# A change to a kernel

A Trainium2 kernel in raw Bass. Each change is traced through the code before it is run; then its result is given, and at the end why.

## The inputs

From the reference program:

~~~python
kernel_name = 'mk_xattn_ffn_d1_seqx_r4_7a5432'
~~~

The reference program's inputs, by name, type and shape:

~~~text
x: float32 [32, 112, 256]
ctx_768: float32 [32, 375, 192]
L0_xattn_ln1_g: float32 [256]
L0_xattn_ln1_b: float32 [256]
L0_xattn_ln2_g: float32 [192]
L0_xattn_ln2_b: float32 [192]
L0_xattn_Wq: float32 [256, 256]
L0_xattn_bq: float32 [256]
L0_xattn_Wk: float32 [192, 256]
L0_xattn_bk: float32 [256]
L0_xattn_Wv: float32 [192, 256]
L0_xattn_bv: float32 [256]
L0_xattn_Wo: float32 [256, 256]
L0_xattn_bo: float32 [256]
L0_ffn_gate_w: float32 [8, 256]
L0_ffn_lb_bias: float32 [8]
L0_ffn_expert_gate_w: float32 [8, 128, 256]
L0_ffn_expert_up_w: float32 [8, 128, 256]
L0_ffn_expert_down_w: float32 [8, 256, 128]
L0_ffn_shared_gate_w: float32 [256, 256]
L0_ffn_shared_up_w: float32 [256, 256]
L0_ffn_shared_down_w: float32 [256, 256]
~~~

## The kernel

This version passes the check below. Parts that the changes do not touch are left out, as marked.

~~~python
from contextlib import ExitStack
import math
import concourse.bass as bass
from concourse import mybir
F32 = mybir.dt.float32
F32R = mybir.dt.float32r
BF16 = mybir.dt.bfloat16
I32 = mybir.dt.int32
ALU = mybir.AluOpType
ACT = mybir.ActivationFunctionType
AX = mybir.AxisListType
EPS = 1e-5
# ... lines 13 to 15 left out
TILE = 128
def attention_and_experts(nc, x, ctx_in, wq_t, wq, wk_t, wk, wv_t, wv, wo, g2_rows, columns, b2_columns,
# ... lines 18 to 20 left out
    B, T, D = x.shape
    K, DC = ctx_in.shape[1:]
    KT = 3
    KP = K // KT
    DT = D // 128
    FA = DC + 2
    FH = FA // 2
    E = lb_rows.shape[1]
    UNITS = down_t.shape[1]
    SHARED = UNITS - E
    BLOCK = GROUP * T
    NB = B // GROUP
    R = B * T
    NT = tile_ids.shape[1]
# ... lines 35 to 38 left out
    CHUNK = gate_up_t.shape[1] // CHUNKS
    RING = 16
    PAIRS = NT // 2
    MOST = (2 * R + E * (TILE - 1)) // TILE
    FIELD = 3
    QUAD = 4
    GATE_UP = DT * 2 * 128
    FIRST = 5
    INS = 5
# ... lines 48 to 53 left out
    assert E == 1 << FIELD and PAIRS % QUAD == 0
    assert T * GROUP == BLOCK and KP * KT == K and B == 32
# ... lines 56 to 59 left out
    with top:
        where = {}
        free = [FROM]
        def over(other, name, shape, dt=F32, skip=0):
            where[name] = where[other] + skip
            size = math.prod(shape[1:]) * (2 if dt is BF16 else 4)
            return nc.alloc_sbuf_tensor_at(name, shape, dt, offset=where[name]), where[name] + size
        def sb(name, shape, dt=F32):
            where[""] = free[0]
            tensor, end = over("", name, shape, dt)
            free[0] = -(-end // 32) * 32
            assert free[0] <= UPTO
# ... lines 72 to 76 left out
        def need(eng, s, n):
            if n > 0:
                eng.wait_ge(s, n)
        def valid(b):
            return 0 <= b < B
        def pair(p):
            return 0 <= p < PAIRS
# ... lines 84 to 88 left out
        ID = sb("identity", [128, 128])
        ER = sb("region_first", [128, E])
        BEFORE = sb("before", [128, E, E])
# ... lines 92 to 95 left out
        ONESB = sb("ones_bf", [T, T], BF16)
# ... lines 97 to 123 left out
        G2 = sb("g2_sb", [128, DC])
        WKA = sb("wk_aug", [128, DT, FA])
        WVA = sb("wv_aug", [128, DT, FA])
        G1S = sb("g1_scaled", [128, DT])
        TQ = sb("q_bias", [128, DT])
        A = sb("a_sb", [128, DT, FA])
        C = sb("c_sb", [FH, 2])
        VO = sb("vo_sb", [FH, 2, D])
        HALF = sb("minus_half", [128, 5])
        STG = sb("stage", [128, 2, CHUNK])
        ST = sb("stats", [128, 5, 6])
# ... lines 135 to 146 left out
        QT = sb("q_t", [FH, 2, 2, 2 * T])
# ... lines 148 to 150 left out
        CT = sb("context_t", [FH, 2, 2, T])
        sb("setup_and_plan", [128, DT * BLOCK])
        SEND = sb("send", [128, RING, SW])
# ... lines 154 to 173 left out
        TAB = sb("tile_words", [1, PAIRS // QUAD], I32)
        EVEN = sb("even_units", [1, PAIRS])
        PK = sb("tile_units", [1, PAIRS])
        PK2 = sb("tile_units2", [1, PAIRS // 2])
        PK4 = sb("tile_units4", [1, PAIRS // QUAD])
        DEST = sb("row_to", [128, DESTS, 2], I32)
        SECOND = sb("is_second", [128, 2, 2])
        DESTF = sb("row_to_f", [128, 2, 2])
        WQT, _ = over("setup_and_plan", "wq_t_sb", [128, DT, D])
        WKT, _ = over("setup_and_plan", "wk_t_sb", [128, DT, DC], skip=4 * DT * D)
        WVT, _ = over("x_norm_t", "wv_t_sb", [128, DT, DC])
        WQ, _ = over("stage", "wq_sb", [128, DT, D])
        WO, _ = over("stage", "wo_sb", [128, DT, D], skip=4 * CHUNK)
        WK, _ = over("x_norm", "wk_sb", [DC // 2, 2, D])
        WV, _ = over("x_norm", "wv_sb", [DC // 2, 2, D], skip=8 * D)
        SG, _ = over("stage", "silu", [128, 2, BLOCK])
        WDS, _ = over("stage", "down_shared", [128, SHARED, D])
        HF, end = over("g2_sb", "hidden", [128, 2, BLOCK])
        assert end <= where["g1_scaled"]
        HL00, _ = over("context_t", "hidden_lo", [128, BLOCK], F32R)
        HL01, _ = over("vo_sb", "hidden_lo1", [128, BLOCK], F32R)
        HH1, end = over("ctx_norm", "hidden_hi_odd", [128, 2, BLOCK], F32R)
        HL1, end = over("ctx_norm", "hidden_lo_odd", [128, 2, BLOCK], F32R, end - where["ctx_norm"])
        assert end <= where["x_norm"]
        def hh(n, u):
            return (HH0, HH1)[n % 2][:, u, :]
        def hl(n, u):
            return HL1[:, u, :] if n % 2 else (HL00, HL01)[u][:, :]
        EXPERT = E * D
        WDE, end = over("ctx_raw", "down_experts", [128, E, D])
        assert end + 12 * NT <= where["ctx_norm"]
        MINE, SKIP, WMT = (over("down_experts", name, [128, NT], skip=4 * EXPERT + 4 * a * NT)[0]
                           for a, name in enumerate(("tile_mine", "tile_skip", "tile_weight")))
        WDEX, end = over("x_norm", "down_experts_halves", [128, E, 2, D], F32R)
        assert 2 * D == GATE_UP
        assert end <= where["probs_t"]
        TH, end = over("probs_t", "tile_hidden", [TILE, 2, 2, TILE])
        assert end <= where["context_t"]
        TSG, _ = over("context_t", "tile_silu", [128, 2, 2, TILE])
        XT = [over(*b)[0] for b in
              [("ctx_norm", "tile0", [TILE, 2, SW], F32, 16 * BLOCK + 64), ("greater", "tile1", [TILE, 2, SW])] +
# ... lines 215 to 222 stand in the diff
                                    ("context_t", "tile_out3", [TILE, 2, D], F32, 16 * TILE),
                                    ("route", "tile_out4", [TILE, 2, D]))]
        assert where["tile_out2"] + 8 * D <= where["probs_t"] and where["tile_out3"] + 8 * D <= where["send"]
        THH, _ = over("send", "tile_hidden_t_hi", [128, 2, 2 * TILE], F32R, 96 * TILE)
        THL, end = over("send", "tile_hidden_t_lo", [128, 2, 2 * TILE], F32R, 112 * TILE)
        assert end <= where["send"] + 4 * RING * SW
        PAST, end = over("setup_and_plan", "past", [NT, NB, E])
        OH, end = over("setup_and_plan", "one_hot", [NT, NB, E], skip=end - where["setup_and_plan"])
        OFT, end = over("setup_and_plan", "of_tile_parts", [NT, 4, NB, E], skip=end - where["setup_and_plan"])
        DIAG, end = over("setup_and_plan", "tiles_diagonal", [NT, 4, NT], skip=end - where["setup_and_plan"])
        assert end <= where["send"]
        TCB, end = over("greater", "tiles_before", [T, NB - 2, E, E])
        assert end <= where["is_ahead"]
        assert 8 * GROUP * D <= 4 * (FIRST + 2) * BLOCK
        BACK = [over(*b)[0] for b in
                (("ctx_raw", "back0", [T, GROUP, 2, D]),
                 ("xn_t_all", "back1", [T, GROUP, 2, D]),
                 ("xn_t_all", "back2", [T, GROUP, 2, D], F32, 4 * B * T))]
        def tiles_through(n):
            return min((2 * BLOCK * (n + 1) + E * (TILE - 1)) // TILE, MOST)
        def pairs_through(n):
            return -(-tiles_through(n) // 2)
        def width(p):
            return min(2, MOST - 2 * p)
        x2t_ps = ps("x2t_ps", [128, 2, 512])
        s_ps = ps("s_ps", [128, 512])
        pt_ps = ps("pt_ps", [128, 512])
        ct_ps = ps("ct_ps", [128, 512])
        o_ps = ps("o_ps", [128, 512])
        tr_ps = ps("tr_ps", [128, 512])
        q_ps = ps("q_ps", [128, 512])
        LOGITS = 2 * 2 * T
        TOTALS = tr_ps[:, 0:2 * E]
        SPREAD = tr_ps[:, 0:4 * NT].rearrange("p (a n) -> p a n", n=NT)
        g_ps = x2t_ps
        u_ps = (s_ps, pt_ps)
        d_ps = (ct_ps, o_ps)
        ht_ps = (tr_ps, q_ps)
        def sums_ps(n):
            return ht_ps if n in (FIRST - 1, NB - 1) else d_ps
# ... lines 263 to 354 left out
        tile_full = [sem(f"tile_full{j}") for j in range(INS)]
        tt_done = sem("tile_t_done")
        tthi_ready = sem("tile_t_hi_ready")
        ttlo_ready = sem("tile_t_lo_ready")
        tg_done = sem("tile_gate_up_done")
        tsilu_ready = sem("tile_silu_ready")
# ... lines 361 to 397 left out
        def sent_of(j, pairs):
            return sum(16 * width(p) for p in range(j, pairs, OUTS))
        def loaded(p):
            return sum(16 * width(q) for q in range(p % INS, p + 1, INS))
# ... lines 402 to 418 left out
        def _(sp):
# ... lines 420 to 433 left out
            def step(i):
# ... lines 435 to 450 left out
                if 0 <= i < E:
                    sp.dma_start(token_rows[i * R:i * R + TILE, :], SEND[:, RING - 1, :]).then_inc(zeroed, 16)
# ... lines 453 to 466 left out
            def load(p):
                rows = [nc.values_load(TROW[0:1, 2 * p + k:2 * p + k + 1], engines=(sp.engine,), min_val=0,
                                       max_val=E * R - TILE,
                                       skip_runtime_bounds_check_because="a tile lies within the regions")
                        for k in range(width(p))]
                if p == 2:
                    sp.wait_ge(d_done, FIRST - 1)
                need(sp, tt_done, p - INS + 1)
                need(sp, destf_ready, p - INS + 1)
                for k in range(width(p)):
                    sp.dma_start(XT[p % INS][:, k, :], token_rows[bass.ds(rows[k], TILE), :])\
                        .then_inc(tile_full[p % INS], 16)
# ... lines 479 to 499 left out
            for p in range(PAIRS):
# ... lines 501 to 513 left out
            for j in range(OUTS):
                sp.wait_ge(ty_sent[j], sent_of(j, PAIRS))
            sp.wait_ge(stored, 16 * (NB + 1))
        @block.gpsimd
        def _(pool):
            nc.gpsimd.memset(ID[:, :], 0.0).then_inc(cleared, 1)
# ... lines 520 to 525 left out
            nc.gpsimd.affine_select(out=ID[:, :], in_=ID[:, :], compare_op=ALU.not_equal, fill=1.0, base=0,
# ... lines 527 to 532 left out
            def send(b, both):
# ... lines 534 to 542 left out
            def lower(n):
                pool.wait_ge(xhi_ready, n + 1)
                need(pool, xlo_ready, n)
                nc.gpsimd.tensor_tensor(XSL[:, n % 2, :, :], XNT[:, :, n * BLOCK:(n + 1) * BLOCK],
                                        XSH[:, n % 2, :, :].bitcast(F32), ALU.subtract).then_inc(xlo_ready, 1)
            def step(i):
# ... lines 549 to 554 left out
                if valid(i + 3):
                    for b in sends(i):
                        send(b, (0,))
# ... lines 558 to 564 left out
                if 0 <= i < CHUNKS:
                    pool.wait_ge(whi_ready, i + 1)
                    n = CHUNK // 128
                    nc.gpsimd.tensor_tensor(GUL[:, i * n:(i + 1) * n, :],
                                            STG[:, i % 2, :].rearrange("p (a b) -> p a b", b=128),
                                            GUH[:, i * n:(i + 1) * n, :].bitcast(F32),
                                            ALU.subtract).then_inc(wlo_ready, 1)
                for b in sends(i):
                    send(b, (1,) if valid(i + 3) else (0, 1))
# ... lines 574 to 578 left out
            def scatter(p):
                pool.wait_ge(ty_ready, min(2 * (p + 1), MOST))
                pool.wait_ge(dest_ready, p + 1)
                for k in range(width(p)):
# ... lines 583 to 586 left out
            for p in range(PAIRS):
                scatter(p)
        @block.vector
        def _(dve):
# ... lines 591 to 695 left out
            def place(s):
# ... lines 697 to 714 left out
                nc.vector.tensor_tensor(SLOT[:, blk, 1], CSUM[:, :], CMAX[:, :], ALU.subtract)\
# ... lines 716 to 723 left out
            def hidden_lower(n, u):
# ... lines 725 to 731 left out
                nc.vector.tensor_tensor(hl(n, u), HF[:, u, :], hh(n, u).bitcast(F32), ALU.subtract)\
                    .then_inc(hlo_ready, 1)
            def lower(n):
                dve.wait_ge(xhi_ready, n + 1)
                dve.wait_ge(xlo_ready, n)
                nc.vector.tensor_tensor(XSL[:, n % 2, :, :], XNT[:, :, n * BLOCK:(n + 1) * BLOCK],
                                        XSH[:, n % 2, :, :].bitcast(F32), ALU.subtract).then_inc(xlo_ready, 1)
# ... lines 739 to 757 left out
            def stages(a, b, k):
# ... lines 759 to 763 left out
                nc.vector.tensor_scalar(WHOLE[:, w, :], NEXT[:, w, :], (TILE - 1) / 2, ROUNDED, ALU.add, ALU.add)\
                    .then_inc(staged, 1)
                dve.wait_ge(staged, at + 1)
                nc.vector.tensor_scalar(WHOLE[:, w, :], WHOLE[:, w, :], -ROUNDED, 1.0 / TILE, ALU.add, ALU.mult)\
                    .then_inc(staged, 1)
                dve.wait_ge(staged, at + 2)
                nc.vector.tensor_tensor(NEW[:, blk, :], WHOLE[:, a + 1:b + 1, :], WHOLE[:, blk, :], ALU.subtract)\
# ... lines 771 to 786 left out
                nc.vector.tensor_tensor(OF[:, 0, blk, :], AHEAD_OF[:, blk, :], WHOLE[:, blk, :], ALU.subtract)\
# ... lines 788 to 802 left out
            def step(i):
# ... lines 804 to 848 left out
                if i == 3:
# ... lines 850 to 854 left out
                    nc.vector.tensor_scalar(PLACE[:, :], ROWI[:, :], float(R // TILE * E * (E - 1) // 2), None, ALU.add)\
# ... lines 856 to 860 left out
                if i == CHUNKS + 3:
                    dve.wait_ge(dhi_ready, 1)
                    nc.vector.tensor_tensor(WDL[:, :, :], WDS[:, :, :], WDH[:, :, :].bitcast(F32), ALU.subtract)\
# ... lines 864 to 898 left out
            nc.vector.scalar_tensor_tensor(out=OF[:, 1, :, :],
                                           in0=NEXT[:, NB, :].unsqueeze(1).broadcast_to([T, NB, E]),
                                           scalar=-float(TILE),
# ... lines 902 to 923 left out
            nc.vector.reciprocal(INV[:, :], CNT[:, :]).then_inc(mean_chain, 1)
            dve.wait_ge(mean_chain, 2)
            nc.vector.tensor_tensor(OF[:, 3, :, :], TOT[0:T, 0, :].unsqueeze(1).broadcast_to([T, NB, E]),
                                    INV[0:T, :].unsqueeze(1).broadcast_to([T, NB, E]), ALU.mult).then_inc(of_ready, 1)
            dve.wait_ge(of_ready, 2)
            dve.wait_ge(plan, 4)
            nc.vector.tensor_tensor(OFT[:, :, :, :], OF[0:NT, :, :, :],
                                    OH[:, :, :].unsqueeze(1).broadcast_to([NT, 4, NB, E]), ALU.mult).then_inc(plan, 1)
            dve.wait_ge(plan, 5)
            nc.vector.tensor_reduce(TILES[:, :], OFT[:, :, :, :].rearrange("p a n e -> p a (n e)"), AX.X, ALU.add)\
                .then_inc(plan, 1)
            dve.wait_ge(plan, 6)
            nc.vector.tensor_scalar(ROWF[:, :], TILES[:, 0:1], place_of_tile, -float(TILE), ALU.subtract, ALU.mult)\
                .then_inc(plan, 1)
            dve.wait_ge(plan, 7)
            nc.vector.tensor_tensor(TILES[:, 0:1], ROWF[:, :], TILES[:, 1:2], ALU.min).then_inc(plan, 1)
            dve.wait_ge(plan, 8)
            nc.vector.tensor_tensor(TILES[:, 1:2], ROWF[:, :], TILES[:, 0:1], ALU.subtract).then_inc(plan, 1)
            dve.wait_ge(plan, 9)
            nc.vector.tensor_tensor(DIAG[:, :, :], ID[0:NT, 0:NT].unsqueeze(1).broadcast_to([NT, 4, NT]),
                                    TILES[:, :].unsqueeze(2).broadcast_to([NT, 4, NT]), ALU.mult)\
                .then_inc(diag_ready, 1)
            step(39)
            dve.wait_ge(spread_done, 1)
            nc.vector.tensor_copy(TROW[:, :], SPREAD[0:1, 0, :]).then_inc(table_ready, 1)
            nc.vector.tensor_copy(EVEN[:, :], SPREAD[0:1, 2, 0:NT:2]).then_inc(plan, 1)
            dve.wait_ge(plan, 10)
            nc.vector.scalar_tensor_tensor(out=PK[:, :], in0=SPREAD[0:1, 2, 1:NT:2], scalar=float(1 << FIELD),
                                           in1=EVEN[:, :], op0=ALU.mult, op1=ALU.add).then_inc(plan, 1)
            nc.vector.tensor_scalar(MINE[:, :], SPREAD[:, 0, :], ROWI[:, 0:1], None, ALU.add).then_inc(plan, 1)
            nc.vector.tensor_scalar(SKIP[:, :], SPREAD[:, 1, :], ROWI[:, 0:1], NOWHERE, ALU.is_gt, ALU.mult)\
                .then_inc(plan, 1)
            nc.vector.tensor_copy(WMT[:, :], SPREAD[:, 3, :]).then_inc(table_ready, 1)
            dve.wait_ge(plan, 11)
            nc.vector.scalar_tensor_tensor(out=PK2[:, :], in0=PK[:, 1:PAIRS:2], scalar=float(1 << 2 * FIELD),
                                           in1=PK[:, 0:PAIRS:2], op0=ALU.mult, op1=ALU.add).then_inc(plan, 1)
            dve.wait_ge(plan, 14)
            nc.vector.scalar_tensor_tensor(out=PK4[:, :], in0=PK2[:, 1:PAIRS // 2:2], scalar=float(1 << 4 * FIELD),
                                           in1=PK2[:, 0:PAIRS // 2:2], op0=ALU.mult, op1=ALU.add).then_inc(plan, 1)
            dve.wait_ge(plan, 15)
            nc.vector.tensor_copy(TAB[:, :], PK4[:, :]).then_inc(table_ready, 1)
# ... lines 965 to 977 stand in the diff
                    need(dve, ty_done, p - 1)
                    n = width(p) * TILE
                    nc.vector.tensor_tensor(THL[:, p % 2, 0:n], ht_ps[p % 2][:, 0:n],
                                            THH[:, p % 2, 0:n].bitcast(F32), ALU.subtract).then_inc(thlo_ready, 1)
                if pair(i - 1):
                    p = i - 1
                    dve.wait_ge(tsilu_ready, p + 1)
                    need(dve, tht_done, p - 1)
                    n = width(p)
                    nc.vector.tensor_tensor(TH[:, p % 2, 0:n, :],
                                            g_ps[:, p % 2, :].rearrange("p (k g n) -> p k g n", k=2, g=2)[:, 0:n, 1, :],
                                            TSG[:, p % 2, 0:n, :], ALU.mult).then_inc(th_ready, 1)
                if pair(i):
                    dve.wait_ge(tile_full[i % INS], loaded(i))
                    need(dve, destf_ready, i - 1)
                    n = width(i)
                    nc.vector.tensor_tensor(SECOND[:, i % 2, 0:n], XT[i % INS][:, 0:n, D + 1], MINE[:, 2 * i:2 * i + n],
                                            ALU.is_gt).then_inc(second_ready, 1)
                if pair(i - 1):
                    p = i - 1
                    dve.wait_ge(second_ready, p + 1)
                    need(dve, dest_ready, p - 1)
                    n = width(p)
                    nc.vector.scalar_tensor_tensor(out=DESTF[:, p % 2, 0:n], in0=SECOND[:, p % 2, 0:n],
                                                   scalar=1.0, in1=XT[p % INS][:, 0:n, D], op0=ALU.mult,
                                                   op1=ALU.add).then_inc(destf_ready, 1)
                if pair(i - 2):
                    p = i - 2
                    dve.wait_ge(destf_ready, p + 1)
                    if p >= DESTS:
                        dve.wait_ge(ty_sent[(p - DESTS) % OUTS], sent_of((p - DESTS) % OUTS, p - DESTS + 1))
                    n = width(p)
                    nc.vector.tensor_tensor(DEST[:, p % DESTS, 0:n], DESTF[:, p % 2, 0:n], SKIP[:, 2 * p:2 * p + n],
                                            ALU.add).then_inc(dest_ready, 1)
                if i < LOW_STEPS:
                    dve.wait_ge(dhi_ready, 2)
                    some = slice(E // LOW_STEPS * i, E // LOW_STEPS * (i + 1))
                    nc.vector.tensor_tensor(WDEX[:, some, 1, :], WDE[:, some, :],
                                            WDEX[:, some, 0, :].bitcast(F32),
                                            ALU.subtract).then_inc(dlo_ready, 1)
# ... lines 1018 to 1023 left out
            for i in range(PAIRS + 4):
                tile_step(i)
# ... lines 1026 to 1041 left out
        def _(act):
            def halves(n):
# ... lines 1044 to 1046 left out
                nc.scalar.activation(XSH[:, n % 2, :, :], XNT[:, :, n * BLOCK:(n + 1) * BLOCK], ACT.Copy)\
                    .then_inc(xhi_ready, 1)
            def silu(n, u):
# ... lines 1050 to 1052 left out
                nc.scalar.activation(SG[:, u, :], g_ps[:, u, 0:BLOCK], ACT.Silu).then_inc(silu_ready, 1)
# ... lines 1054 to 1056 left out
            def hidden_upper(n, u):
# ... lines 1058 to 1062 left out
                nc.scalar.activation(hh(n, u), HF[:, u, :], ACT.Copy).then_inc(hhi_ready, 1)
            def step(i):
# ... lines 1065 to 1071 left out
                if i % 2 == 0 and valid(i + 2):
# ... lines 1073 to 1075 left out
                    nc.scalar.activation(X1T[:, :, :].rearrange("p a b -> p (a b)"), tr_ps[:, 0:4 * T], ACT.Copy)\
                        .then_inc(x1t_ready, 1)
                if valid(i + 2):
                    act.wait_ge(x2t_done, i + 3)
                    need(act, s_done, i + 1)
                    nc.scalar.activation(X2T[:, i % 2, :, :], x2t_ps[0:FH, :, 0:K], ACT.Copy).then_inc(x2t_ready, 1)
# ... lines 1082 to 1088 left out
                if valid(i - 4):
                    b = i - 4
                    act.wait_ge(xnt_done, b + 1)
                    nc.scalar.activation(XNT[:, :, b * T:(b + 1) * T],
                                         tr_ps[:, 0:2 * T].rearrange("p (a b) -> p a b", b=T), ACT.Copy)\
# ... lines 1094 to 1111 left out
                    act.wait_ge(nm_ready, i + 6)
                    if b == RING - 1:
                        act.wait_ge(zeroed, 16 * E)
                    need(act, sent[b % RING], 32 * (b // RING))
                    nc.scalar.activation(SEND[0:T, b % RING, 0:D], X[:, b, :], ACT.Identity,
                                         bias=NM[0:T, j, 3:4], scale=RS[0:T, j, 3:4]).then_inc(xn_ready, 1)
                if 0 <= i < CHUNKS:
                    act.wait_ge(stage_full[i % 2], 16 * (i // 2 + 1))
                    n = CHUNK // 128
                    nc.scalar.activation(GUH[:, i * n:(i + 1) * n, :],
                                         STG[:, i % 2, :].rearrange("p (a b) -> p a b", b=128), ACT.Copy)\
                        .then_inc(whi_ready, 1)
                if valid(i - 1):
                    b = i - 1
                    act.wait_ge(ct_done, b + 1)
                    need(act, o_done, b - 1)
                    nc.scalar.activation(CT[:, b % 2, :, :].rearrange("p a b -> p (a b)"), ct_ps[0:FH, 0:2 * T],
                                         ACT.Copy).then_inc(ct_ready, 1)
                if i == CHUNKS + 3:
                    act.wait_ge(shared_full, 16)
                    nc.scalar.activation(WDH[:, :, :], WDS[:, :, :], ACT.Copy).then_inc(dhi_ready, 1)
                if i == 39:
                    act.wait_ge(down_full, 16)
                    act.wait_ge(pt_done, B)
                    act.wait_ge(s_done, B)
                    act.wait_ge(q_done, B // 2)
                    nc.scalar.activation(WDEX[:, :, 0, :], WDE[:, :, :], ACT.Copy).then_inc(dhi_ready, 1)
                if i in (18, 22, 33, 35, 37):
                    halves((18, 22, 33, 35, 37).index(i))
            two = lambda a: a.rearrange("(t p) n -> p t n", t=2)
            for dst, src in ((WVT[:, :, :], two(wv_t)), (WQT[:, :, :], two(wq_t)), (WO[:, :, :], two(wo))):
                act.dma_start(dst, src).then_inc(setup_full, 16)
            for dst, src in ((LBR[:, :], lb_rows), (GW[:, :, :], two(gate_w_t)), (ER[:, :], region_rows),
                             (TOKEN[:, :], tile_ids[0:T, 0:B])):
                act.dma_start(dst, src).then_inc(tables_full, 16)
            act.wait_ge(vec_made, 1)
            nc.scalar.activation(WARM[:, :], ONES[:, 0:1], ACT.Exp).then_inc(warm, 1)
            act.wait_ge(bias_done, 1)
            for i in range(-5, LAST + 1):
                step(i)
            act.wait_ge(table_ready, 3)
# ... lines 1153 to 1164 stand in the diff
                    need(act, ty_done, p - 1)
                    n = width(p) * TILE
                    nc.scalar.activation(THH[:, p % 2, 0:n], ht_ps[p % 2][:, 0:n], ACT.Copy)\
                        .then_inc(thhi_ready, 1)
                if pair(i - 1):
                    p = i - 1
                    act.wait_ge(tg_done, p + 1)
                    need(act, th_ready, p - 1)
                    n = width(p)
                    nc.scalar.activation(TSG[:, p % 2, 0:n, :],
                                         g_ps[:, p % 2, :].rearrange("p (k g n) -> p k g n", k=2, g=2)[:, 0:n, 0, :],
                                         ACT.Silu).then_inc(tsilu_ready, 1)
                if pair(i - 4):
                    p = i - 4
                    act.wait_ge(ty_done, p + 1)
                    need(act, ty_sent[p % OUTS], 32 * (p // OUTS))
                    for k in range(width(p)):
                        nc.scalar.activation(YO[p % OUTS][:, k, :], u_ps[p % 2][:, k * D:(k + 1) * D], ACT.Copy,
                                             scale=WMT[:, 2 * p + k:2 * p + k + 1]).then_inc(ty_ready, 1)
                if i in HALVES_AT:
                    halves(HALVES_AT[i])
            for i in range(PAIRS + 4):
                tile_step(i)
            for n in range(FIRST, NB):
                silu(n, 0)
                hidden_upper(n, 0)
                silu(n, 1)
                hidden_upper(n, 1)
                if n + 2 < NB:
                    halves(n + 2)
        @block.tensor
        def _(pe):
            pe.wait_ge(vec_made, 1)
            for _ in range(WARM_UP):
                nc.tensor.matmul(pt_ps[:, 0:128], ONES[:, :], ONES[:, :], start=True, stop=True)
            pe.wait_ge(setup_full, 16 * N_SETUP)
            for et in range(DT):
                for dt in range(DT):
                    nc.tensor.matmul(tr_ps[:, et:et + 1], WQ[:, dt, et * 128:(et + 1) * 128], COL[:, 1, dt:dt + 1],
                                     start=dt == 0, stop=dt == DT - 1)
            for at, w in ((2, WK), (4, WV)):
                for et in range(DT):
                    for ft in range(2):
                        last = nc.tensor.matmul(tr_ps[:, at + et:at + et + 1], w[:, ft, et * 128:(et + 1) * 128],
                                                B2C[:, ft:ft + 1], start=ft == 0, stop=ft == 1)
            last.then_inc(bias_done, 1)
# ... lines 1211 to 1216 left out
            for h in range(2):
                for et in range(DT):
                    last = nc.tensor.matmul(q_ps[0:FH, h:h + 1], WKA[:, et, h * FH:(h + 1) * FH], TQ[:, et:et + 1],
                                            start=et == 0, stop=et == DT - 1)
            last.then_inc(fold_done, 1)
            def fold_values():
                for h, bank in ((0, ct_ps), (1, o_ps)):
                    for et in range(DT):
                        last = nc.tensor.matmul(bank[0:FH, 0:D], WVA[:, et, h * FH:(h + 1) * FH], WO[:, et, :],
                                                start=et == 0, stop=et == DT - 1)
                last.then_inc(fold_done, 1)
            pe.wait_ge(made, 4)
            def count_rows(s):
# ... lines 1230 to 1232 left out
                for jj in range(GROUP):
                    last = nc.tensor.matmul(counts[:, (jj + 1) * E:], ONESB[:, :],
                                            SELB[:, jj, :].unsqueeze(1).broadcast_to([T, GROUP - jj, E]),
                                            start=False, stop=jj == GROUP - 1)
                return last
            def into(n, u, g, bank, free, done):
# ... lines 1239 to 1241 left out
                for kt in range(DT):
                    at = (u * DT + kt) * 2 + g
                    for w, v in ((GUH, XSH), (GUH, XSL), (GUL, XSH)):
                        last = nc.tensor.matmul(bank[:, 0:BLOCK], w[:, at, :], v[:, n % 2, kt, :],
                                                start=k == 0, stop=k == 3 * DT - 1)
                        k += 1
                last.then_inc(done, 1)
            def gate(n, u):
# ... lines 1250 to 1254 left out
                into(n, u, 0, g_ps[:, u, :], silu_ready, g_done)
# ... lines 1256 to 1262 left out
            def sums(n, first, upto):
                for j in range(first, upto):
                    k = 0
                    for u in range(SHARED):
                        for h, w in ((hh(n, u), WDH), (hh(n, u), WDL), (hl(n, u), WDH)):
                            last = nc.tensor.matmul(sums_ps(n)[j // 2][0:T, (j % 2) * D:(j % 2 + 1) * D],
# ... lines 1269 to 1271 left out
                return last
# ... lines 1273 to 1282 left out
            def logits(i):
                if i in LOGITS_AT:
# ... lines 1285 to 1292 left out
                    for jj in range(2):
                        b = 2 * p + jj
                        for kt in range(DT):
                            last = nc.tensor.matmul(logits_ps(p)[:, jj * E:(jj + 1) * E],
                                                    XNT[:, kt, b * T:(b + 1) * T], GW[:, kt, :],
                                                    start=kt == 0, stop=kt == DT - 1)
                    last.then_inc(lg_done, 1)
# ... lines 1300 to 1307 left out
            def step(i):
                if i % 2 == 0 and valid(i + 2):
                    pe.wait_ge(n1_ready, i + 4)
                    need(pe, xnt_ready, i - 4)
                    for kt in range(DT):
                        for jj in range(2):
                            last = nc.tensor.transpose(tr_ps[:, (2 * kt + jj) * T:(2 * kt + jj + 1) * T],
                                                       N1[:, (i + 2 + jj) % 4, kt * 128:(kt + 1) * 128], ID[0:T, 0:T])
                    last.then_inc(x1t_done, 1)
                if valid(i + 1):
# ... lines 1318 to 1321 left out
                    for h in range(2):
                        last = nc.tensor.matmul(s_ps[0:T, 0:K], QT[:, (b // 2) % 2, h, (b % 2) * T:(b % 2 + 1) * T],
                                                X2T[:, b % 2, h, :], start=h == 0, stop=h == 1)
                    last.then_inc(s_done, 1)
                if valid(i + 2):
# ... lines 1327 to 1331 left out
                    for h in range(2):
                        for t in range(KT):
                            last = nc.tensor.transpose(x2t_ps[0:FH, h, t * KP:(t + 1) * KP],
                                                       X2N[:, b % 4, t, h * FH:(h + 1) * FH], ID[0:KP, 0:KP])
                    last.then_inc(x2t_done, 1)
                if i % 2 == 0 and valid(i + 2):
# ... lines 1338 to 1342 left out
                    for h in range(2):
                        for kt in range(DT):
                            last = nc.tensor.matmul(q_ps[0:FH, h * 2 * T:(h + 1) * 2 * T],
                                                    A[:, kt, h * FH:(h + 1) * FH], X1T[:, kt, :],
                                                    start=kt == 0, stop=kt == DT - 1)
                    last.then_inc(q_done, 1)
                if valid(i - 4):
# ... lines 1350 to 1354 left out
                    for kt in range(DT):
                        last = nc.tensor.transpose(tr_ps[:, kt * T:(kt + 1) * T],
                                                   SEND[0:T, b % RING, kt * 128:(kt + 1) * 128], ID[0:T, 0:T])
                    last.then_inc(xnt_done, 1)
                if valid(i):
                    pe.wait_ge(exp_ready, i + 1)
                    need(pe, pt_ready, i)
                    for t in range(KT):
                        last = nc.tensor.transpose(pt_ps[0:KP, t * T:(t + 1) * T],
                                                   P[:, i % 2, t * KP:(t + 1) * KP], ID[0:T, 0:T])
                    last.then_inc(pt_done, 1)
                if valid(i - 1):
# ... lines 1367 to 1371 left out
                    for h in range(2):
                        for t in range(KT):
                            last = nc.tensor.matmul(ct_ps[0:FH, h * T:(h + 1) * T],
                                                    X2N[:, b % 4, t, h * FH:(h + 1) * FH], PT[:, b % 2, t, :],
                                                    start=t == 0, stop=t == KT - 1)
                    last.then_inc(ct_done, 1)
                if valid(i - 2):
# ... lines 1379 to 1387 left out
                        pe.wait_ge(bo_full, 16)
                    for h in range(2):
                        last = nc.tensor.matmul(o_ps[0:T, 0:D], CT[:, b % 2, h, :], VO[:, h, :],
                                                start=h == 0, stop=h == 1)
                    last.then_inc(o_done, 1)
                if i == 35:
                    down(DOWN_AT[i])
                if i >= BESIDE_O:
                    logits(i)
                    counts(i)
                if i == 38:
                    pe.wait_ge(part_ready, 1)
                    pe.wait_ge(xnt_ready, B)
                    pe.wait_ge(lg_ready, B // 2)
                    nc.tensor.matmul(TOTALS, ONES[:, :], PART[:, :, :].rearrange("p w e -> p (w e)"),
                                     start=True, stop=True).then_inc(tot_done, 1)
                if i == 40:
                    pe.wait_ge(diag_ready, 1)
                    pe.wait_ge(tot_ready, 1)
                    nc.tensor.matmul(tr_ps[:, 0:4 * NT], ONES[0:NT, :], DIAG[:, :, :].rearrange("p a n -> p (a n)"),
                                     start=True, stop=True).then_inc(spread_done, 1)
                if i in GATED:
                    gate_up(*GATED[i])
                if i in DOWN_AT and i > 35:
                    down(DOWN_AT[i])
            for i in range(-5, LAST):
                step(i)
                if i == -2:
                    fold_values()
            gu_hi, gu_lo = (w.rearrange("p a n -> p (a n)")[:, SHARED * GATE_UP:]
                            for w in (GUH[:, :, :], GUL[:, :, :]))
            wd = WDEX[:, :, :, :].rearrange("p e h n -> p (e h n)")
            def expert_at(p, k):
                bit = FIELD * (2 * (p % QUAD) + k)
                unit = GATE_UP.bit_length() - 1
                word = words[p // QUAD]
                part = ((word >> bit - unit) & (E - 1) * GATE_UP if bit > unit else
                        (word & E - 1 << bit) << unit - bit)
                part = nc.s_assert_within(part, 0, (E - 1) * GATE_UP,
                                          skip_runtime_bounds_check_because="a field has the number of an expert")
                r = pe.alloc_register()
# ... lines 1429 to 1442 stand in the diff
                    for k in range(width(p)):
                        last = nc.tensor.transpose(ht_ps[p % 2][:, k * TILE:(k + 1) * TILE], TH[:, p % 2, k, :],
                                                   ID[:, :])
# ... lines 1446 to 1460 stand in the diff
                    last.then_inc(tg_done, 1)
                if pair(i - 4):
                    p = i - 4
                    if p == 0:
                        pe.wait_ge(dlo_ready, 1 + LOW_STEPS)
                    pe.wait_ge(thlo_ready, p + 1)
                    need(pe, ty_ready, 2 * (p - 1))
                    for k in range(width(p)):
                        for n, (h, v) in enumerate(((0, THH), (1, THH), (0, THL))):
                            last = nc.tensor.matmul(u_ps[p % 2][:, k * D:(k + 1) * D],
                                                    v[:, p % 2, k * TILE:(k + 1) * TILE],
                                                    wd[:, h * D:][:, bass.ds(begins[p, k], D)],
                                                    start=n == 0, stop=n == 2)
                    last.then_inc(ty_done, 1)
            def words_of(some):
                return [nc.values_load(TAB[0:1, w:w + 1], engines=(pe.engine,), min_val=0,
                                       max_val=(1 << 8 * FIELD) - 1,
                                       skip_runtime_bounds_check_because="it has eight fields") for w in some]
            WORDS = PAIRS // QUAD
            pe.wait_ge(table_ready, 3)
            words = words_of(range(WORDS // 2))
            pe.wait_ge(hlo_ready, SHARED * FIRST)
            pe.wait_ge(hhi_ready, SHARED * FIRST)
            pe.wait_ge(off_ready, NB)
            pe.wait_ge(lg_ready, B // 2)
# ... lines 1486 to 1496 stand in the diff
                if i == PAIRS + 1:
                    pe.wait_ge(th_ready, PAIRS - 1)
                    gate(FIRST, 0)
                if i == PAIRS + 2:
                    pe.wait_ge(th_ready, PAIRS)
                    gate(FIRST, 1)
            pe.wait_ge(ty_ready, 2 * (PAIRS - 1))
            up(FIRST, 0)
            pe.wait_ge(ty_ready, MOST)
            up(FIRST, 1)
            for n in range(FIRST + 1, NB):
                gate_up(n, 0)
                gate_up(n, 1)
                down(n - 1)
            down(NB - 1)
def kernel(x, ctx_768, L0_xattn_ln1_g, L0_xattn_ln1_b, L0_xattn_ln2_g, L0_xattn_ln2_b, L0_xattn_Wq, L0_xattn_bq,
           L0_xattn_Wk, L0_xattn_bk, L0_xattn_Wv, L0_xattn_bv, L0_xattn_Wo, L0_xattn_bo, L0_ffn_gate_w,
           L0_ffn_lb_bias, L0_ffn_expert_gate_w, L0_ffn_expert_up_w, L0_ffn_expert_down_w, L0_ffn_shared_gate_w,
           L0_ffn_shared_up_w, L0_ffn_shared_down_w):
    import numpy as np
    import concourse.bacc as bacc
    from concourse.bass_utils import run_bass_kernel_spmd
    a = np.asarray
    T = x.shape[1]
    E = L0_ffn_lb_bias.shape[0]
    tokens = x.shape[0] * T
    tiles = 2 * tokens // 128 + E
    rows = lambda v: np.broadcast_to(v.astype(np.float32), (128, v.shape[0]))
    cols = lambda v: a(v).reshape(2, 128).T
    halves = lambda w: a(w).reshape(-1, 128, a(w).shape[-1])
    gate = np.concatenate([halves(L0_ffn_shared_gate_w), a(L0_ffn_expert_gate_w)])
    up = np.concatenate([halves(L0_ffn_shared_up_w), a(L0_ffn_expert_up_w)])
    gate_up = np.stack([gate, up], axis=1).reshape(-1, 2, 128, 2, 128).transpose(4, 0, 3, 1, 2).reshape(128, -1)
    shared_down = a(L0_ffn_shared_down_w).T.reshape(2, 128, -1)
    down = np.concatenate([shared_down, a(L0_ffn_expert_down_w).transpose(0, 2, 1)]).transpose(1, 0, 2)
    ins = {
        "x": a(x), "ctx_in": a(ctx_768),
        "wq_t": a(L0_xattn_Wq).T, "wq": a(L0_xattn_Wq), "wk_t": a(L0_xattn_Wk).T, "wk": a(L0_xattn_Wk),
        "wv_t": a(L0_xattn_Wv).T, "wv": a(L0_xattn_Wv), "wo": a(L0_xattn_Wo),
        "g2_rows": np.broadcast_to(a(L0_xattn_ln2_g), (128, 192)),
        "columns": np.stack([cols(v) for v in (L0_xattn_ln1_g, L0_xattn_ln1_b, L0_xattn_bq, L0_xattn_bk,
# ... lines 1538 to 1560 left out
~~~

## The check

Each version is built for the chip and then run in the instruction-level simulator with its race detector on. The run must end, and the outputs must be finite and agree with the reference within bounds. A version can fail by a data race, a semaphore race, a deadlock, NaN or inf, wrong values, a read of memory that it has not written, or a refusal by the build. The simulator fills memory that was never written with NaN and refuses most reads of bytes that still belong to an earlier tile. The race detector takes semaphore waits and drains, with what follows from them, as order. Queue order serves between TensorE's matmuls and transposes, except in the row-tile case below; on another engine it does not order a compute instruction's write after an earlier compute instruction's read, whatever the distance. It also counts as data races, when nothing orders them, two engines on one PSUM bank and 32-partition quadrant, reads included; two matmuls from different row tiles of one tiling mode into one bank and quadrant; and two Pool instructions in which different Q7 cores both read or both write the same 16 partitions, the cores being counted from each operand's start partition. A wait on an engine's compute instruction covers its earlier compute instructions. Most reads of SBUF or PSUM bytes last written under another tensor's name are refused, padding included.

## Change 1, to the kernel above

~~~diff
--- before.py
+++ after.py
@@ -215,8 +215,13 @@
               [("ctx_norm", f"tile{j}", [TILE, 2, SW], F32, 32 * (SW // 4 + 1) * (j - 2)) for j in range(2, INS)]]
         assert where["tile0"] + 8 * SW <= where["x_norm"] and where["tile1"] + 8 * SW <= where["rank"]
         assert where["tile4"] + 8 * SW <= where["tile0"]
-        XTH, _ = over("send", "tile_t_hi", [128, 2, 4 * TILE], F32R)
-        XTL, _ = over("send", "tile_t_lo", [128, 2, 4 * TILE], F32R, 32 * TILE)
+        XTH = [over(*b)[0] for b in (("send", "tile_t_hi0", [128, 4 * TILE], F32R),
+                                     ("send", "tile_t_hi1", [128, 4 * TILE], F32R, 16 * TILE),
+                                     ("g2_sb", "tile_t_hi2", [128, 4 * TILE], F32R))]
+        XTL = [over(*b)[0] for b in (("send", "tile_t_lo0", [128, 4 * TILE], F32R, 32 * TILE),
+                                     ("send", "tile_t_lo1", [128, 4 * TILE], F32R, 48 * TILE),
+                                     ("setup_and_plan", "tile_t_lo2", [128, 4 * TILE], F32R))]
+        assert where["g2_sb"] + 16 * TILE <= where["g1_scaled"] and where["setup_and_plan"] + 16 * TILE <= where["send"]
         YO = [over(*b)[0] for b in (("send", "tile_out0", [TILE, 2, D], F32, 64 * TILE),
                                     ("send", "tile_out1", [TILE, 2, D], F32, 80 * TILE),
                                     ("x_norm", "tile_out2", [TILE, 2, D], F32, 8 * EXPERT),
@@ -965,13 +970,17 @@
             for i in range(40, LAST + 1):
                 step(i)
             dve.wait_ge(table_ready, 3)
+            def rows_lower(q):
+                dve.wait_ge(tthi_ready, q + 1)
+                need(dve, tg_done, q - 2)
+                n = width(q) * DT * TILE
+                nc.vector.tensor_tensor(XTL[q % 3][:, 0:n], d_ps[q % 2][:, 0:n], XTH[q % 3][:, 0:n].bitcast(F32),
+                                        ALU.subtract).then_inc(ttlo_ready, 1)
             def tile_step(i):
-                if pair(i):
-                    dve.wait_ge(tthi_ready, i + 1)
-                    need(dve, tg_done, i - 1)
-                    n = width(i) * DT * TILE
-                    nc.vector.tensor_tensor(XTL[:, i % 2, 0:n], d_ps[i % 2][:, 0:n], XTH[:, i % 2, 0:n].bitcast(F32),
-                                            ALU.subtract).then_inc(ttlo_ready, 1)
+                if i == 0:
+                    rows_lower(0)
+                if pair(i + 1):
+                    rows_lower(i + 1)
                 if pair(i - 3):
                     p = i - 3
                     dve.wait_ge(thhi_ready, p + 1)
@@ -1153,12 +1162,16 @@
             act.wait_ge(lg_done, B // 2)
             for j in range(RING):
                 act.wait_ge(sent[j], 32 * B // RING)
+            def rows_upper(q):
+                act.wait_ge(tt_done, q + 1)
+                need(act, tg_done, q - 2)
+                n = width(q) * DT * TILE
+                nc.scalar.activation(XTH[q % 3][:, 0:n], d_ps[q % 2][:, 0:n], ACT.Copy).then_inc(tthi_ready, 1)
             def tile_step(i):
-                if pair(i):
-                    act.wait_ge(tt_done, i + 1)
-                    need(act, tg_done, i - 1)
-                    n = width(i) * DT * TILE
-                    nc.scalar.activation(XTH[:, i % 2, 0:n], d_ps[i % 2][:, 0:n], ACT.Copy).then_inc(tthi_ready, 1)
+                if i == 0:
+                    rows_upper(0)
+                if pair(i + 1):
+                    rows_upper(i + 1)
                 if pair(i - 3):
                     p = i - 3
                     act.wait_ge(tht_done, p + 1)
@@ -1429,14 +1442,17 @@
                 pe.reg_mov(r, part)
                 return pe.snap(r, min_val=0, max_val=(E - 1) * GATE_UP)
             begins = {}
+            def transposes(q):
+                pe.wait_ge(tile_full[q % INS], loaded(q))
+                need(pe, ttlo_ready, q - 1)
+                for k in range(width(q)):
+                    for kt in range(DT):
+                        last = nc.tensor.transpose(d_ps[q % 2][:, (k * DT + kt) * TILE:(k * DT + kt + 1) * TILE],
+                                                   XT[q % INS][:, k, kt * 128:(kt + 1) * 128], ID[:, :])
+                last.then_inc(tt_done, 1)
             def tile_step(i):
-                if pair(i):
-                    pe.wait_ge(tile_full[i % INS], loaded(i))
-                    for k in range(width(i)):
-                        for kt in range(DT):
-                            last = nc.tensor.transpose(d_ps[i % 2][:, (k * DT + kt) * TILE:(k * DT + kt + 1) * TILE],
-                                                       XT[i % INS][:, k, kt * 128:(kt + 1) * 128], ID[:, :])
-                    last.then_inc(tt_done, 1)
+                if pair(i + 1):
+                    transposes(i + 1)
                 if pair(i - 3):
                     p = i - 3
                     pe.wait_ge(th_ready, p + 1)
@@ -1446,15 +1462,16 @@
                     last.then_inc(tht_done, 1)
                 if pair(i - 1):
                     p = i - 1
-                    pe.wait_ge(ttlo_ready, p + 1)
+                    if not pair(i + 1):
+                        pe.wait_ge(ttlo_ready, p + 1)
                     for k in range(width(p)):
                         at = expert_at(p, k)
                         begins[p, k] = at
                         n = 0
                         for kt in range(DT):
                             cols = slice((k * DT + kt) * TILE, (k * DT + kt + 1) * TILE)
-                            for w, v in ((gu_hi, XTH), (gu_lo, XTH), (gu_hi, XTL)):
-                                last = nc.tensor.matmul(g_ps[:, p % 2, k * 256:(k + 1) * 256], v[:, p % 2, cols],
+                            for w, v in ((gu_hi, XTH[p % 3]), (gu_lo, XTH[p % 3]), (gu_hi, XTL[p % 3])):
+                                last = nc.tensor.matmul(g_ps[:, p % 2, k * 256:(k + 1) * 256], v[:, cols],
                                                         w[:, kt * 2 * TILE:][:, bass.ds(at, 2 * TILE)],
                                                         start=n == 0, stop=n == 3 * DT - 1)
                                 n += 1
@@ -1486,11 +1503,11 @@
             pe.wait_ge(tot_ready, 1)
             sums(FIRST - 1, 0, GROUP // 2)
             pe.wait_ge(fin_ready, 2 * (FIRST - 1))
-            tile_step(0)
+            transposes(0)
             sums(FIRST - 1, GROUP // 2, GROUP).then_inc(d_done, 1)
             words += words_of(range(WORDS // 2, WORDS))
             pe.wait_ge(h_ready, SHARED * FIRST)
-            for i in range(1, PAIRS + 4):
+            for i in range(PAIRS + 4):
                 if i == 3:
                     pe.wait_ge(fin_ready, 2 * FIRST)
                 tile_step(i)
~~~

### Trace

1. The hunks, in diff order.
 - Layout: `XTH` and `XTL` go from one two-slot tensor to lists of three tensors. Slots 0 and 1 stay in `send`; `tile_t_hi2` goes over `g2_sb` and `tile_t_lo2` over `setup_and_plan`.
 - Vector: `rows_lower(q)` takes pair 0 and then pair i+1 in step i. It uses `d_ps[q % 2]`, `XTL[q % 3]`, `tthi_ready`, `tg_done` and `ttlo_ready`.
 - Scalar: `rows_upper(q)` has the same shift and writes `XTH[q % 3]`.
 - Tensor: `transposes(q)` runs one pair ahead and gains `need(pe, ttlo_ready, q - 1)`.
 - Gate/up matmuls: the `ttlo_ready` wait stays only where `pair(i + 1)` is false, and operands are indexed by `p % 3`.
 - Driver: `transposes(0)` replaces `tile_step(0)`, and the loop starts at 0.

2. Bytes of slots 0 and 1. `tile_t_hi0` is at send+0 and `hi1` at +2048; `lo0` is at +4096 and `lo1` at +6144, ending at 8192 = 64*TILE, where `tile_out0` starts. These are the old bytes, with no overlap.

3. Sizes of the new homes. With DC = 192 and DT = 2, `g2_sb`, `wk_aug` and `wv_aug` take 768 + 1568 + 1552 bytes before rounding up to `g1_scaled`, so 2048 bytes fit. `setup_and_plan` has 4*DT*BLOCK bytes. The printed `8 * GROUP * D <= 4 * (FIRST + 2) * BLOCK`, with D = 256 and GROUP = 4 (two banks, two blocks each in `sums`), gives BLOCK of at least 293. That makes the region at least 2344 bytes, above 2048. Both new asserts hold.

4. Is `g2_sb` still live when `hi2` is first written? `HF` lies there and is read by `hidden_upper` on ScalarE and `hidden_lower` on VectorE. PE waits `hlo_ready` and `hhi_ready` for `SHARED * FIRST` before `transposes(0)`. ScalarE writes `hi2` in `rows_upper(2)` after `tt_done` 3, which follows those waits. Earlier `HF` reads and writes are thus ordered.

5. Does `HF` return too early? It is next needed for block FIRST, whose `up(FIRST, 0)` stands after the tile loop on PE. The Trainium skill's TensorE page says matmuls start and complete in program order, so the `up` result follows every read of `hi2`. The VectorE hidden product for FIRST needs that result, but the lines holding its wait are left out. VectorE's own reads of `hi2` reach PE through `ttlo_ready`, so the same chain covers them.

6. Is `setup_and_plan` live when `lo2` is written? The plan's `OH` and `OFT` reads are closed by `plan` waits 5 and 6. `DIAG` is read by PE for `spread_done`, which VectorE waits before `TROW`. `rows_lower(2)` comes after `table_ready` 3, so these accesses are past. `PAST` is read in unprinted lines; the chain `plan` 4 to 9 follows on the same engine, and a wait on an engine's compute instruction covers its earlier compute instructions. Every printed overlay of this region is setup or plan data.

7. Who writes what the matmuls read? `rows_upper(q)` and `rows_lower(q)` write columns 0 to n under the same list member that pair q reads. Full width gives n = 512; a last pair of width 1 gives 256, and the loop over `width(p)` reads only 256. No bytes are read under another name.

8. First trips on PE:
 - T0: `tile_full[0]`, bank `ct_ps`, `tt_done` 1. `fin_ready` 2*(FIRST-1) precedes it. `sums(FIRST - 1, ...)` uses `ht_ps`, since `sums_ps` singles out FIRST-1, so there is no clash with `d_ps`.
 - i = 0: T1 into `o_ps`, need 0, `tt_done` 2.
 - i = 1: T2 waits `ttlo_ready` 1, then `ct_ps` again; then gate/up 0 needs `ttlo_ready` 1, which T2 already waited.
 - i = 2: T3 waits `ttlo_ready` 2, then gate/up 1.
 
 In general T(i+1) waits i, exactly the p+1 that gate/up needs.

9. PSUM bank safety. The PSUM page of the Trainium skill makes any two engines on one bank and quadrant a collision. T(q) reuses the bank of q-2 after `ttlo_ready` q-1, which is VectorE's read of q-2; that waited `tthi_ready`, so ScalarE's read is over too. VectorE reads bank q only after `tthi_ready` q+1. ScalarE's next use of that bank is q+2, after T(q+2). ScalarE on q+1 is in the other bank.

10. Could slot reuse overwrite operands? `rows_upper(3)` writes slot 0 after `tg_done` 1, that is, gate/up 0 finished. For q = 10 it waits `tg_done` 8, so pair 7, the slot's last user, is finished. `rows_lower` has the same wait. VectorE's own read of `XTH` for q-3 was required by that gate/up through `ttlo_ready`. Nothing remains open here.

11. Is there a cycle? PE step i first needs `ttlo_ready` i, which VectorE posts first in step i-1. That needs `tthi_ready` i+1, posted first by ScalarE in step i-1, which needs `tt_done` i+1, posted first by PE in step i-1. `tg_done` for `rows_upper(i+1)` is i-1, from PE step i-1. The rest of VectorE step i-2 needs silu of pair i-3, hence gate/up in PE step i-2. Every edge goes backward. At i = 3, PE waits `fin_ready` 2*FIRST before T4. VectorE step 2 needs only T4's predecessor T3, issued in PE step 2, so VectorE can again finish step 2 first, as far as it could before.

12. Do the loads keep up? T(i+1) in step i needs tile i+1. `load(q)` waits `tt_done` q-4 and `destf_ready` q-4; pair q-5's `DESTF` is written in VectorE step q-4, well before PE step q-1. `load(2)` waits `d_done` FIRST-1, the downs before `sums(FIRST - 1)`. `load(5)` may overwrite `XT[0]` once T0 and `DESTF` of pair 0 are complete, which covers both kinds of reader. What SP does between loads is partly left out. A store there waiting on a VectorE step whose start now needs one more tile could close a cycle; no printed line shows one.

13. The last trips. At i = PAIRS-1, `pair(i + 1)` is false, so the explicit `ttlo_ready` PAIRS-1 wait stands; at i = PAIRS it waits PAIRS. VectorE posts exactly PAIRS increments (pair 0 plus 1 to PAIRS-1), as do ScalarE and PE on theirs. Later `down(n)` use of `d_ps` follows the final `ttlo_ready` wait.

14. `g_ps` and `ht_ps`. The tht block still waits `th_ready` i-2 ahead of gate/up i-1, so bank p%2 of `g_ps` has been consumed by pair p-2. Gate/up 0 falls in step 1, after the `h_ready` wait. `words` is extended before the loop, and `expert_at` is called in the same order.

15. Legality. `XTH` is written by ScalarE to SBUF as F32R from PSUM. `XTL` takes one PSUM and one SBUF input on VectorE, so the one-PSUM-input rule is kept. Matmul operands are SBUF, K = 128, outputs 256 columns in one bank.

16. Weighing. No printed line fails. The riskiest new access is the gate/up read of `XTL[p % 3]` without its own wait; `need(pe, ttlo_ready, q - 1)` with q = p+2 closes it. Next is `hi2` over `HF`, closed by the `hhi_ready` and `hlo_ready` waits. The remaining doubt is the unprinted SP loop. The forecast is a pass.

Verdict before the run: it passes the check (chance of passing: 85 in 100).

### Result

The version failed with a data race.

~~~text
RaceCondition: Single-core race (core 0)
WRITE(tile_silu_167) without proper synchronization with prior op WRITE(tile_t_lo2_178) which is DVE instruction #871, but this WRITE is only synchronized with DVE instructions through #866.
Prior Instruction I-3768 : DVE TensorTensor wait:S[tile_t_hi_ready]>=3 out=[dt.float32r@tile_t_lo2_178_set:[[512, 128], [1, 512]]] in=[dt.float32@ct_ps_set:[[512, 128], [1, 512]], dt.float32@tile_t_hi2_175_set:[[512, 128], [1, 512]]] op=AluOpType.subtract  update:S[tile_t_lo_ready]++1
Current Instruction I-5302 : ACT Activation wait:S[tile_gate_up_done]>=2 out=[dt.float32@tile_silu_167_set+256:[[512, 128], [1, 256]]] in=[dt.float32@x2t_ps_set+512:[[1024, 128], [256, 2], [1, 128]], 0, 1, 0] func=ActivationFunctionType.Silu  update:S[tile_silu_ready]++1
~~~

## Trying a fix

The message pairs VectorE's write of `tile_t_lo2` (#871, pair 2) with ScalarE's write of the second half of `tile_silu` for pair 1, ordered only through VectorE #866. Step 6 missed this overlay. `CT` has 16*T bytes and `setup_and_plan` follows it. `HF` must end by `g1_scaled`, so 8*BLOCK <= 3904 and T <= 122: the 2048 bytes of `TSG` at `context_t` run on into `setup_and_plan`. `tile_out3`, from `context_t` + 2048, also crosses `tile_t_lo2`. The new `("setup_and_plan", "tile_t_lo2", ...)` line set both off. A repair needs 2048 bytes unused throughout the tile loop; further waits would not stop live values being overwritten. `vo_sb` has exactly 8*D = 2048; its printed overlay, `HL01`, serves only even blocks: blocks 0, 2 and 4 before the loop, block 6 after.

~~~diff
--- before.py
+++ after.py
@@ -221,6 +221,6 @@
         XTL = [over(*b)[0] for b in (("send", "tile_t_lo0", [128, 4 * TILE], F32R, 32 * TILE),
                                      ("send", "tile_t_lo1", [128, 4 * TILE], F32R, 48 * TILE),
-                                     ("setup_and_plan", "tile_t_lo2", [128, 4 * TILE], F32R))]
-        assert where["g2_sb"] + 16 * TILE <= where["g1_scaled"] and where["setup_and_plan"] + 16 * TILE <= where["send"]
+                                     ("vo_sb", "tile_t_lo2", [128, 4 * TILE], F32R))]
+        assert where["g2_sb"] + 16 * TILE <= where["g1_scaled"] and where["vo_sb"] + 16 * TILE <= where["minus_half"]
         YO = [over(*b)[0] for b in (("send", "tile_out0", [TILE, 2, D], F32, 64 * TILE),
                                     ("send", "tile_out1", [TILE, 2, D], F32, 80 * TILE),
~~~

`tile_t_lo2` no longer meets `tile_silu` or `tile_out3`. Its first write follows `tt_done` 3 through `tthi_ready`, hence after PE's last `VO` matmul and both `sums(FIRST - 1, ...)` reads of `HL01`. Block 6 rewrites `HL01` only from results of `up`, which follow the tile matmuls. The assert holds at equality. The remaining risks are an unprinted overlay and a later fault in the unprinted SP loop; a pass is likelier. Chance of passing: 86 in 100.

The patched version passed the check.

The run confirms that the move clears the reported race and reveals no second fault; the patched version was not run on a chip. It cures the fault, keeping all three slots, the run-ahead and every wait. "further waits would not stop live values being overwritten" is too strong, as is the need for bytes "unused throughout the tile loop": waits for each last use could, though not at the present place in VectorE's order. That `HL01` is rewritten "only from results of `up`" guesses at left-out lines.

## Why change 1 failed

The rule, from the code's layout and the check, is that tensors sharing bytes, whatever their names, need the last use of one value ordered before the first write of the next. Before the change both low-part slots lay in `send`, which `TSG` and `tile_out3` end short of. A chip would be harmed too: gate/up of pair 2 can read silu values as the low part, and the Trainium skill's page "Trainium Architecture — The Big Picture" calls unsynchronised concurrent access to the same memory a real hazard (not run on a chip).

The trace in hindsight. Step 6 went wrong: "Every printed overlay of this region is setup or plan data." It looked only at tensors placed by the name `setup_and_plan` and not at overlays placed by the name `context_t` that reach past its end.

The printed assert on `tile_out3` was the plainest sign: it keeps that end only below `where["send"]`, the far end of `setup_and_plan`. `ID[0:T, 0:T]` on a 128-wide `ID` limits T to 128, so `tile_out3` had to meet `tile_t_lo2` even without the message.

Step 7's "No bytes are read under another name" is therefore false, since silu may be the last writer of `tile_t_lo2` bytes. Step 10 checked reuse only among the slots themselves, so its "Nothing remains open here" was too wide. Step 16 named the wrong risks, and its "No printed line fails" overlooked these overlaps.

Step 11 is off by one: from i = 2 on, `ttlo_ready` i is posted by `rows_lower(i - 1)` in VectorE step i-2, and it needs `tthi_ready` i and `tt_done` i; every edge still goes backward. Step 3's sizes stand but prove only that `tile_t_lo2` stays inside the region.

To carry over. When a change places a buffer over a named region, compute byte intervals for every live overlay that can reach those bytes, whichever region it is placed by, because an overlay may run past the region it is named after. An assert on the new buffer's end does not show that the bytes are free.
